# A change to a kernel

A Trainium2 kernel in raw Bass. Each change is traced through the code before it is run; then its result is given, and at the end why.

## The inputs

From the reference program:

~~~python
kernel_name = 'mk_adj_ffn_d1_adj_r2_6849b8'
~~~

The reference program's inputs, by name, type and shape:

~~~text
x: float32 [8, 1024, 128]
adj: int32 [1024, 1024]
L0_gnn_W: float32 [128, 128]
L0_gnn_a: float32 [256, 1]
L0_ffn_Wq_pk: float32 [128, 1024]
L0_ffn_pk_keys: float32 [2, 128, 8, 64]
L0_ffn_Wq: float32 [128, 1024]
L0_ffn_keys_table: float32 [131072, 128]
L0_ffn_values_table: float32 [131072, 128]
L0_ffn_Wo: float32 [1024, 128]
~~~

## The kernel

This version passes the check below. Parts that the changes do not touch are left out, as marked.

~~~python
from contextlib import ExitStack
import concourse.bass as bass
from concourse import mybir
ALU = mybir.AluOpType
ACT = mybir.ActivationFunctionType
F32 = mybir.dt.float32
BF16 = mybir.dt.bfloat16
I32 = mybir.dt.int32
U32 = mybir.dt.uint32
AX_X = mybir.AxisListType.X
P = 128
BATCH = 8
N = 1024
TILES = N // P
HEADS = 8
DK = 64
TOPK = 16
NUM_KV = P * P
# ... lines 19 to 25 stand in the diff
TAKEN = -3e38
STAIRS = [(0, 1, 16), (1, 1, 8), (2, 2, 5), (4, 4, 3), (8, 8, 1)]
CAND = sum(i * j for _, i, j in STAIRS)
def gat_and_product_key_attention(nc, x, adj, W, WT, a, WqpkT, keysT, Wq, table, Wo, out):
    with ExitStack() as ctx:
        def sb(name, shape, dt=F32):
            return ctx.enter_context(nc.sbuf_tensor(name, shape, dt))
        def bank(name, shape):
            return ctx.enter_context(nc.psum_tensor(name, shape, F32))
        def sem(name):
# ... lines 36 to 43 stand in the diff
        w_t = sb("w_t", [P, P])
        a_sb = sb("a_sb", [P, 2])
        a_ext = sb("a_ext", [P, P + 1])
        w_dst = sb("w_dst", [P, P])
# ... lines 48 to 50 left out
        wq_cur = sb("wq_cur", [P, P])
        xin = sb("xin", [P, TILES, P])
        hn = sb("hn", [P, N])
        hnT = sb("hnT", [P, N])
        wh = sb("wh", [P, TILES, P + 1])
        dst = sb("dst", [P, N])
# ... lines 57 to 69 left out
        xt = sb("xt", [P, 2, P])
# ... lines 71 to 73 left out
        cand = sb("cand", [P, 2, CAND])
        cleft = sb("cleft", [P, CAND])
        top = sb("top", [P, TOPK])
# ... lines 77 to 89 stand in the diff
        qT = sb("qT", [P, TILES * P])
        prob = sb("prob", [P, N])
        probT = sb("probT", [P, N])
        oT = sb("oT", [P, P])
        nmax = sb("nmax", [P, 1])
        psum_row = sb("psum_row", [P, 1])
        rz = sb("rz", [P, 1])
        R_MAX, R_M0, R_NM, R_SUM, R_RECIP, R_STD, R_RSTD = range(7)
        ps_sim = bank("ps_sim", [P, 2, KV])
        ps_t = bank("ps_t", [P, 4, P])
        ps_q = bank("ps_q", [P, 4, P])
        ps_s = bank("ps_s", [P, N])
        ps_p = bank("ps_p", [P, 2, 4 * P])
        ps_o = bank("ps_o", [P, 4 * P])
        pw_ps = ps_q[:, 1:3, :].rearrange("p a b -> p (a b)")
        oT_ps = ps_o[:, 0:P]
        y_ps = ps_o[:, P:2 * P]
        wh_ps = ps_o[:, 2 * P:3 * P + 1]
        in_dma = sem("in_dma")
        adj_dma = sem("adj_dma")
        x_dma = sem("x_dma")
        out_dma = sem("out_dma")
        rows_dma = [sem(f"rows_dma{t}") for t in range(UNITS)]
        consts = sem("consts")
# ... lines 114 to 117 left out
        pk_copied = sem("pk_copied")
# ... lines 119 to 124 left out
        hnT_copied = sem("hnT_copied")
        wh_mm = sem("wh_mm")
        wh_copied = sem("wh_copied")
        dst_mm = sem("dst_mm")
        dst_copied = sem("dst_copied")
# ... lines 130 to 132 left out
        g_tp_copied = sem("g_tp_copied")
        g_mm = sem("g_mm")
        g_neg = sem("g_neg")
# ... lines 136 to 138 left out
        g_xn = sem("g_xn")
        g_xnT = sem("g_xnT")
        g_xnT_copied = sem("g_xnT_copied")
        xt_copied = sem("xt_copied")
        sim_mm = sem("sim_mm")
        sim_read = sem("sim_read")
        wq_copied = sem("wq_copied")
        q_mm = sem("q_mm")
        q_copied = sem("q_copied")
        top_ready = sem("top_ready")
        exp_top = sem("exp_top")
        idx_ready = sem("idx_ready")
        rows_summed = sem("rows_summed")
        diag_ready = sem("diag_ready")
        pw_mm = sem("pw_mm")
        k_tp = sem("k_tp")
        k_copied = sem("k_copied")
        s_mm = sem("s_mm")
        max_ready = sem("max_ready")
        p_exp = sem("p_exp")
        p_tp = sem("p_tp")
        p_copied = sem("p_copied")
        o_mm = sem("o_mm")
        o_copied = sem("o_copied")
        y_mm = sem("y_mm")
        y_added = sem("y_added")
# ... lines 165 to 168 left out
        HALVES = [1 + (t >= 4) for t in range(TILES)]
        HALVES_ALL = sum(HALVES)
        def halves(n, t):
            return n * HALVES_ALL + sum(HALVES[:t])
# ... lines 173 to 178 left out
        def _(sp):
# ... lines 180 to 182 left out
            sp.dma_start(a_sb[:], a).then_inc(in_dma, 16)
            sp.dma_start(wpk_t, WqpkT).then_inc(in_dma, 16)
            sp.dma_start(keys_t, keysT).then_inc(in_dma, 16)
            sp.dma_start(wq[:], Wq.rearrange("p (h n) -> p h n", h=HEADS)).then_inc(in_dma, 16)
            sp.dma_start(wo[:], Wo.rearrange("(h p) n -> p h n", p=P)).then_inc(in_dma, 16)
            sp.dma_start(mask[:].bitcast(I32), adj.rearrange("(t p) n -> p t n", p=P)).then_inc(adj_dma, 16)
            def stores(b):
                for t in range(TILES):
                    sp.wait_ge(y_added, b * HEADS * UNITS + (HEADS - 1) * UNITS + t + 1)
                    sp.sem_inc(sp_mark, 1)
                    src = acc[:, bass.ds(b % 2, 1), t * P:(t + 1) * P].rearrange("p o n -> p (o n)")
                    dst_ = out[bass.ds(b, 1), t * P:(t + 1) * P, :].rearrange("o p n -> (o p) n")
                    sp.dma_start(dst_, src).then_inc(out_dma, 16)
            with sp.Fori(0, BATCH - 1) as b:
                sp.wait_ge(g_neg, (b + 1) * TILES)
                sp.wait_ge(g_xn, (b + 1) * TILES)
                sp.sem_inc(sp_mark, 1)
                sp.dma_start(xin[:], x[bass.ds(b + 1, 1)].rearrange("o (t p) d -> (o p) t d", p=P)) \
                    .then_inc(x_dma, 16)
                stores(b)
            stores(BATCH - 1)
            sp.wait_ge(out_dma, BATCH * TILES * 16)
        @block.gpsimd
# ... lines 206 to 212 stand in the diff
            nc.gpsimd.affine_select(out=ident[:], in_=ident[:], compare_op=ALU.not_equal, fill=1.0,
                                    base=0, pattern=[[-1, P]], channel_multiplier=1).then_inc(consts, 1)
            nc.gpsimd.affine_select(out=causal[:], in_=causal[:], compare_op=ALU.is_ge, fill=-BIG,
                                    base=0, pattern=[[-1, P]], channel_multiplier=1).then_inc(consts, 1)
            def gathers(t):
                for k in range(TOPK):
                    pool.indirect_dma_start(
                        out=ring[:, t % RING, k, :], out_offset=None, in_=table,
                        in_offset=bass.IndirectOffsetOnAxis(ap=idx[:, t, k:k + 1], axis=0),
                        bounds_check=HEADS * NUM_KV - 1, oob_is_err=True).then_inc(rows_dma[t], 16)
# ... lines 223 to 236 left out
        def _(act):
            def projection(bn):
                act.wait_ge(hvar, bn + 1)
                nc.scalar.activation(rstd[:], mv[:, :, 1], ACT.Sqrt).then_inc(hstd, 1)
                for c in range(2):
                    act.wait_ge(hn_tp, 2 * bn + c + 1)
                    nc.scalar.copy(hnT[:, c * 512:(c + 1) * 512], ps_p[:, c, :]).then_inc(hnT_copied, 1)
                for t in range(TILES):
                    act.wait_ge(wh_mm, TILES * bn + t + 1)
# ... lines 246 to 265 stand in the diff
                               ps_t[:, 1, :]).then_inc(g_xnT_copied, 1)
            def choose_begin(b, a_unit, t):
                if not isinstance(a_unit, int) or a_unit >= 2:
                    act.wait_ge(q_mm, a_unit - 1)
                act.wait_ge(g_xnT_copied, b * TILES + t + 1)
                act.sem_inc(act_mark, 1)
                nc.scalar.copy(xt[:, t % 2, :],
                               xnT[:, bass.ds(b % 2, 1), t * P:(t + 1) * P].rearrange("p o n -> p (o n)")) \
                    .then_inc(xt_copied, 1)
            def choose_query(a_unit, t):
                act.wait_ge(q_mm, a_unit + 1)
                nc.scalar.mul(qT[:, t * P:(t + 1) * P], ps_q[:, 0, :], float(P) ** -0.5).then_inc(q_copied, 1)
            def choose_softmax(a_unit):
                act.wait_ge(top_ready, a_unit + 1)
                nc.scalar.activation(ew[:], top[:], ACT.Exp, bias=ntop[:, 0:1],
                                     accum_out=ewsum[:, 0:1]).then_inc(exp_top, 1)
            def query_weights(h, heads_done):
                act.wait_ge(q_mm, heads_done * UNITS)
                act.sem_inc(act_mark, 1)
                nc.scalar.copy(wq_cur[:], wq[:, bass.ds(h, 1), :].rearrange("p o n -> p (o n)")) \
# ... lines 286 to 293 stand in the diff
                act.wait_ge(k_tp, n * UNITS + t + 1)
                nc.scalar.copy(kT[:, t * P:(t + 1) * P], ps_t[:, 0, :]).then_inc(k_copied, 1)
            def attend(n, t):
                cols = (t + 1) * P
                act.wait_ge(max_ready, n * UNITS + t + 1)
                nc.scalar.activation(prob[:, 0:cols], ps_s[:, 0:cols], ACT.Exp, bias=nmax[:, 0:1],
                                     accum_out=psum_row[:, 0:1]).then_inc(p_exp, 1)
                for c in range(HALVES[t]):
                    m = min(512, cols - 512 * c)
                    act.wait_ge(p_tp, halves(n, t) + c + 1)
                    nc.scalar.copy(probT[:, c * 512:c * 512 + m], ps_p[:, c, 0:m]).then_inc(p_copied, 1)
                act.wait_ge(o_mm, n * UNITS + t + 1)
                nc.scalar.copy(oT[:], oT_ps).then_inc(o_copied, 1)
            for g in range(4):
                act.wait_ge(pk_mm, g + 1)
                nc.scalar.copy(pk[:].rearrange("p h s n -> p (h s n)")[:, g * 512:(g + 1) * 512],
                               ps_p[:, g % 2, :]).then_inc(pk_copied, 1)
            act.wait_ge(aux_mm, 1)
            nc.scalar.copy(w_ext[:, P:P + 1], wh_ps[:, 0:1]).then_inc(aux_copied, 1)
            nc.scalar.copy(w_dst[:], wh_ps[:, 1:P + 1]).then_inc(aux_copied, 1)
# ... lines 314 to 342 stand in the diff
            last = BATCH - 1
            with act.Fori(0, HEADS - 1) as h:
                head(last, h, last * HEADS + h, False, True)
            head(last, HEADS - 1, BATCH * HEADS - 1, False, False)
# ... lines 347 to 358 stand in the diff
                    ins.then_inc(hn_tp, 1)
                for t in range(TILES):
                    pe.wait_ge(hnT_copied, 2 * bn + t // 4 + 1)
                    if t:
                        pe.wait_ge(wh_copied, TILES * bn + t)
                    else:
                        pe.wait_ge(g_neg, TILES * bn)
                        pe.wait_ge(aux_copied, 2)
# ... lines 367 to 389 stand in the diff
                for j in range(TILES):
# ... lines 391 to 396 stand in the diff
            def similarities(h, a_unit, t):
                pe.wait_ge(xt_copied, a_unit + 1)
                if not isinstance(a_unit, int) or a_unit >= 2:
                    pe.wait_ge(sim_read, a_unit - 1)
                nc.tensor.matmul(ps_sim[:, t % 2, :], xt[:, t % 2, :],
                                 pk[:, bass.ds(h, 1), :, :].rearrange("p o s n -> p (o s n)"),
# ... lines 403 to 409 stand in the diff
            def weigh(n, t):
                u = n * UNITS + t
                pe.wait_ge(rows_dma[t], (n + 1) * TOPK * 16)
                pe.wait_ge(diag_ready, (u + 1) * PE_ROWS)
                pe.wait_ge(rows_summed, u)
                for k in range(PE_ROWS):
                    ins = nc.tensor.matmul(pw_ps, diag[:, k, :], ring[:, t % RING, k, :],
                                           start=(k == 0), stop=(k == PE_ROWS - 1))
                ins.then_inc(pw_mm, 1)
            def scores(n, t):
                u = n * UNITS + t
                pe.wait_ge(rows_summed, u + 1)
                pe.wait_ge(k_copied, u)
                nc.tensor.transpose(ps_t[:, 0, :], kv[:, t, 0:P], ident[:]).then_inc(k_tp, 1)
# ... lines 424 to 431 stand in the diff
                    m = min(512, cols - 512 * c)
                    nc.tensor.matmul(ps_s[:, c * 512:c * 512 + m], q, kT[:, c * 512:c * 512 + m],
                                     start=True, stop=(c < HALVES[t] - 1))
                nc.tensor.matmul(ps_s[:, t * P:cols], ident[:], causal[:], start=False, stop=True) \
                    .then_inc(s_mm, 1)
# ... lines 437 to 448 stand in the diff
                                                  prob[:, j * P:(j + 1) * P], ident[:])
                    ins.then_inc(p_tp, 1)
                pe.wait_ge(o_copied, u)
                pe.wait_ge(p_copied, halves(n, t) + HALVES[t])
                for j in range(t + 1):
                    ins = nc.tensor.matmul(oT_ps, kv[:, j, P:KV], probT[:, j * P:(j + 1) * P],
                                           start=(j == 0), stop=(j == t))
                ins.then_inc(o_mm, 1)
                pe.wait_ge(o_copied, u + 1)
                pe.wait_ge(y_added, u)
                nc.tensor.matmul(y_ps, oT[:], wo[:, bass.ds(h, 1), :].rearrange("p o n -> p (o n)"),
                                 start=True, stop=True).then_inc(y_mm, 1)
            graph_rows = [None]
            pe.wait_ge(in_dma, 7 * 16)
            for g in range(4):
                if g >= 2:
                    pe.wait_ge(pk_copied, g - 1)
                for j in range(4):
                    m = 4 * g + j
                    ins = nc.tensor.matmul(ps_p[:, g % 2, j * P:(j + 1) * P], wpk_t[:, m, :], keys_t[:, m, :],
                                           start=True, stop=True)
                ins.then_inc(pk_mm, 1)
            pe.wait_ge(a_ready, 2)
# ... lines 472 to 498 stand in the diff
            last = BATCH - 1
            with pe.Fori(0, HEADS - 1) as h:
# ... lines 501 to 503 left out
        def _(dve):
            steps = [0]
            def step(ins):
                steps[0] += 1
                ins.then_inc(dve_step, 1)
                return steps[0]
            def after(count):
                dve.wait_ge(dve_step, count)
# ... lines 512 to 515 left out
            def projection(bn):
                dve.wait_ge(x_dma, 16 * (bn + 1))
                for t in range(TILES):
                    c = step(nc.vector.bn_stats(stat[:, t, :], xin[:, t, :]))
                after(c)
                for t in range(TILES):
                    c = step(nc.vector.bn_aggr(mv[:, t, :], stat[:, t, :]))
                after(c)
                nc.vector.tensor_scalar(mv[:, :, 1], mv[:, :, 1], EPS, None, ALU.add).then_inc(hvar, 1)
                dve.wait_ge(hstd, bn + 1)
                c = step(nc.vector.reciprocal(rstd[:], rstd[:]))
                after(c)
                dve.wait_ge(g_mm, TILES * bn)
# ... lines 529 to 536 stand in the diff
                dve.wait_ge(g_exp, g)
                c = step(nc.vector.tensor_tensor(edge[:], dst[:], m, ALU.add))
# ... lines 539 to 547 left out
                after(c1)
                c1 = step(nc.vector.tensor_scalar(row[:, R_NM:R_NM + 1], row[:, R_M0:R_M0 + 1], -1.0, None, ALU.mult))
# ... lines 550 to 555 stand in the diff
                dve.wait_ge(g_mm, g + 1)
                c = step(nc.vector.tensor_scalar(hp[:], wh_ps[:, 0:P], row[:, R_RECIP:R_RECIP + 1], None, ALU.mult))
                after(c)
                nc.vector.tensor_scalar(hneg[:], hp[:], 0.0, None, ALU.min).then_inc(g_neg, 1)
                xrow = xin[:, bass.ds(it, 1), :].rearrange("p o n -> p (o n)")
# ... lines 561 to 566 stand in the diff
                after(c)
                c = step(nc.vector.bn_stats(gstat[:], x1[:]))
                if not first:
                    dve.wait_ge(out_dma, 16 * TILES * (bn - 1))
                c1 = step(nc.vector.tensor_scalar(
                    acc[:, bass.ds(bn % 2, 1), bass.ds(it * P, P)].rearrange("p o n -> p (o n)"),
                    x1[:], 0.0, None, ALU.add))
                after(c)
# ... lines 575 to 580 stand in the diff
                dve.wait_ge(g_xnT, g)
                nc.vector.tensor_scalar(xn[:], x1[:], gmv[:, 0:1], row[:, R_RSTD:R_RSTD + 1],
                                        ALU.subtract, ALU.mult).then_inc(g_xn, 1)
            row_sum = [0]
            def add_row(n, t, k):
# ... lines 586 to 601 stand in the diff
                sim = [ps_sim[:, t % 2, s * P:(s + 1) * P] for s in range(2)]
                dve.wait_ge(sim_mm, a_unit + 1)
                dve.sem_inc(dve_mark, 1)
                m = [step(nc.vector.max(side[:, s, 0, 0:8], sim[s])) for s in range(2)]
                for s in range(2):
                    after(m[s])
                    m[s] = step(nc.vector.match_replace(left[:, s, :], side[:, s, 0, 0:8], sim[s], TAKEN))
                for s in range(2):
                    step(nc.vector.max_index(sidx[:, s, 0:8], side[:, s, 0, 0:8], sim[s]))
                for s in range(2):
                    after(m[s])
                    m[s] = step(nc.vector.max(side[:, s, 0, 8:16], left[:, s, :]))
                for s in range(2):
                    after(m[s])
                    m[s] = step(nc.vector.max_index(sidx[:, s, 8:16], side[:, s, 0, 8:16], left[:, s, :]))
                after(m[0])
                hrow = head_row[:, bass.ds(h, 1)]
                c = step(nc.vector.tensor_scalar(side[:, 0, 1, :], sidx[:, 0, :], hrow, None, ALU.add))
                after(m[1])
                nc.vector.tensor_scalar(side[:, 1, 1, :], sidx[:, 1, :], float(P), None, ALU.mult) \
                    .then_inc(sim_read, 1)
                return c
            def choose_sums(n, t, a_unit, c, add):
# ... lines 625 to 637 left out
                c = step(nc.vector.max(top[:, 0:8], cand[:, 0, :]))
                add(n, t, PE_ROWS + 3)
# ... lines 640 to 674 stand in the diff
            dve.wait_ge(in_dma, 7 * 16)
            nc.vector.tensor_copy(a_ext[:, 0:1], a_sb[:, 0:1]).then_inc(a_ready, 1)
            nc.vector.tensor_copy(a_ext[:, 1:P + 1], a_sb[:, 1:2].broadcast_to([P, P])).then_inc(a_ready, 1)
            projection(0)
            dve.wait_ge(adj_dma, 16)
            for t in range(TILES):
# ... lines 681 to 688 stand in the diff
            clear_steps()
            def row_max(n, t):
                dve.wait_ge(s_mm, n * UNITS + t + 1)
                nc.vector.tensor_reduce(nmax[:], ps_s[:, 0:(t + 1) * P], AX_X, ALU.max, negate=True) \
                    .then_inc(max_ready, 1)
            def add_head(b, n, t):
                u = n * UNITS + t
                dve.wait_ge(p_exp, u + 1)
                c = step(nc.vector.reciprocal(rz[:], psum_row[:]))
                after(c)
                dve.wait_ge(y_mm, u + 1)
# ... lines 700 to 729 stand in the diff
                    head(b, h, b * HEADS + h, True, True)
            last = BATCH - 1
# ... lines 732 to 734 left out
def kernel(x, adj, L0_gnn_W, L0_gnn_a, L0_ffn_Wq_pk, L0_ffn_pk_keys, L0_ffn_Wq, L0_ffn_keys_table,
# ... lines 736 to 741 left out
    ins = {
# ... lines 743 to 758 left out
~~~

## The check

Each version is built for the chip and then run in the instruction-level simulator with its race detector on. The run must end, and the outputs must be finite and agree with the reference within bounds. A version can fail by a data race, a semaphore race, a deadlock, NaN or inf, wrong values, a read of memory that it has not written, or a refusal by the build. The simulator fills memory that was never written with NaN and refuses most reads of bytes that still belong to an earlier tile.

## Change 1, to the kernel above

~~~diff
--- before.py
+++ after.py
@@ -19,7 +19,7 @@
 KV = 2 * P
 RING = 4
 UNITS = TILES
-PE_ROWS = 6
+PE_ROWS = 8
 EPS = 1e-5
 ALPHA = 0.2
 BIG = 1e30
@@ -36,8 +36,8 @@
             return ctx.enter_context(nc.semaphore(name))
         ident = sb("ident", [P, P])
         causal = sb("causal", [P, P])
-        rank_u = sb("rank_u", [P, CAND], U32)
-        rank = sb("rank", [P, CAND], BF16)
+        rank_u = sb("rank_u", [P, CAND, TOPK], U32)
+        rank = sb("rank", [P, CAND, TOPK], BF16)
         head_row = sb("head_row", [P, HEADS])
         mask = sb("mask", [P, TILES, N])
         w_ext = sb("w_ext", [P, P + 1])
@@ -77,13 +77,14 @@
         ntop = sb("ntop", [P, 1])
         pos = sb("pos", [P, TOPK], U32)
         posb = sb("posb", [P, TOPK], BF16)
-        is_at = sb("is_at", [P, TOPK, CAND], BF16)
-        hot = sb("hot", [P, TOPK, CAND])
+        is_at = sb("is_at", [P, CAND, TOPK], BF16)
+        hot = sb("hot", [P, CAND, TOPK])
         ew = sb("ew", [P, TOPK])
         ewsum = sb("ewsum", [P, 2])
         wgt = sb("wgt", [P, UNITS, TOPK])
         idx = sb("idx", [P, UNITS, TOPK], U32)
         ring = sb("ring", [P, RING, TOPK, KV])
+        part = sb("part", [P, KV])
         kv = sb("kv", [P, TILES, KV])
         diag = sb("diag", [P, PE_ROWS, P])
         kT = sb("kT", [P, TILES * P])
@@ -206,7 +207,7 @@
         def _(pool):
             nc.gpsimd.memset(ident[:], 0.0).then_inc(consts, 1)
             nc.gpsimd.memset(causal[:], 0.0).then_inc(consts, 1)
-            nc.gpsimd.iota(rank_u[:], pattern=[[1, CAND]], base=0, channel_multiplier=0).then_inc(consts, 1)
+            nc.gpsimd.iota(rank_u[:], pattern=[[1, CAND], [0, TOPK]], base=0, channel_multiplier=0).then_inc(consts, 1)
             for h in range(HEADS):
                 nc.gpsimd.memset(head_row[:, h:h + 1], float(h * NUM_KV)).then_inc(consts, 1)
             pool.wait_ge(consts, 3 + HEADS)
@@ -246,20 +247,22 @@
                     nc.scalar.copy(wh[:, t, :], wh_ps).then_inc(wh_copied, 1)
                 for c in range(2):
                     act.wait_ge(dst_mm, 2 * bn + c + 1)
-                    nc.scalar.copy(dst[:, c * 512:(c + 1) * 512], ps_s[:, c * 512:(c + 1) * 512]) \
-                        .then_inc(dst_copied, 1)
-            def graph_row(bn, it):
-                g = bn * TILES + it
+                    nc.scalar.copy(dst[:, c * 512:(c + 1) * 512], ps_p[:, c, :]).then_inc(dst_copied, 1)
+            def graph_exp(g):
                 act.wait_ge(g_edge, g + 1)
                 nc.scalar.activation(hn[:], edge[:], ACT.Exp, bias=row[:, R_NM:R_NM + 1],
                                      accum_out=row[:, R_SUM:R_SUM + 1]).then_inc(g_exp, 1)
+            def graph_copy(g):
                 for c in range(2):
                     act.wait_ge(g_tp, 2 * g + c + 1)
                     nc.scalar.copy(hnT[:, c * 512:(c + 1) * 512], ps_p[:, c, :]).then_inc(g_tp_copied, 1)
+            def graph_elu(g):
                 act.wait_ge(g_neg, g + 1)
                 nc.scalar.activation(hneg[:], hneg[:], ACT.Exp).then_inc(g_elu, 1)
+            def graph_sqrt(g):
                 act.wait_ge(g_var, g + 1)
                 nc.scalar.activation(row[:, R_STD:R_STD + 1], row[:, R_STD:R_STD + 1], ACT.Sqrt).then_inc(g_std, 1)
+            def graph_keep(bn, it, g):
                 act.wait_ge(g_xnT, g + 1)
                 act.sem_inc(act_mark, 1)
                 nc.scalar.copy(xnT[:, bass.ds(bn % 2, 1), bass.ds(it * P, P)].rearrange("p o n -> p (o n)"),
@@ -286,8 +289,7 @@
                     .then_inc(wq_copied, 1)
             def diagonals(n, t):
                 act.wait_ge(pw_mm, n * UNITS + t)
-                if t == 0:
-                    act.wait_ge(idx_ready, (n + 1) * UNITS)
+                act.wait_ge(idx_ready, n * UNITS + t + 1)
                 for k in range(PE_ROWS):
                     nc.scalar.mul(diag[:, k, :], ident[:], wgt[:, t, k:k + 1]).then_inc(diag_ready, 1)
             def attend_begin(n, t):
@@ -314,29 +316,61 @@
             act.wait_ge(in_dma, 7 * 16)
             nc.scalar.copy(wq_cur[:], wq[:, 0, :]).then_inc(wq_copied, 1)
             projection(0)
+            graph_exp(0)
+            graph_copy(0)
             for it in range(TILES):
-                graph_row(0, it)
+                graph_elu(it)
+                if it < TILES - 1:
+                    graph_exp(it + 1)
+                graph_sqrt(it)
+                graph_keep(0, it, it)
+                if it < TILES - 1:
+                    graph_copy(it + 1)
                 choose_begin(0, it, it)
+                choose_softmax(it)
                 choose_query(it, it)
-                choose_softmax(it)
-            def head(b, h, n, graph, ahead):
-                if ahead:
+            choose_begin(0, UNITS, 0)
+            diagonals(0, 0)
+            query_weights(1, 1)
+            def head(b, h, n, graph, ahead, first=False):
+                if ahead and not first:
                     query_weights((h + 1) % HEADS, n + 1)
                 for t in range(UNITS):
-                    if t == 4 and graph:
-                        graph_row(b + 1, h)
-                    if ahead:
-                        choose_begin(b + (h + 1) // HEADS, (n + 1) * UNITS + t, t)
-                    diagonals(n, t)
+                    if graph:
+                        g = n + TILES
+                        if t == 1:
+                            graph_exp(g)
+                        if t == 2:
+                            graph_copy(g)
+                        if t == 4:
+                            graph_elu(g)
+                        if t == 5:
+                            graph_sqrt(g)
+                        if t == 6:
+                            graph_keep(b + 1, h, g)
                     if t:
                         attend(n, t - 1)
+                    elif not first:
+                        attend(n - 1, UNITS - 1)
+                    if t < UNITS - 1:
+                        diagonals(n, t + 1)
+                    elif ahead:
+                        diagonals(n + 1, 0)
                     if ahead:
+                        t1 = (t + 1) % UNITS
+                        n1 = n + 1 + (t + 1) // UNITS
+                        choose_begin(n1 // HEADS if graph else BATCH - 1, n1 * UNITS + t1, t1)
                         choose_softmax((n + 1) * UNITS + t)
                     attend_begin(n, t)
                     if ahead:
                         choose_query((n + 1) * UNITS + t, t)
-                attend(n, UNITS - 1)
-            with act.Fori(0, BATCH - 1) as b:
+                if not ahead:
+                    attend(n, UNITS - 1)
+            projection(1)
+            head(0, 0, 0, True, True, True)
+            with act.Fori(1, HEADS) as h:
+                head(0, h, h, True, True)
+            with act.Fori(1, BATCH - 1) as b:
                 projection(b + 1)
                 with act.Fori(0, HEADS) as h:
                     head(b, h, b * HEADS + h, True, True)
@@ -347,12 +381,14 @@
         @block.tensor
         def _(pe):
             def projection(bn):
+                if not isinstance(bn, int):
+                    pe.wait_ge(p_copied, halves((bn - 1) * HEADS, 0) - HALVES[-1])
+                elif bn:
+                    pe.wait_ge(g_tp_copied, 2 * TILES)
+                else:
+                    pe.wait_ge(pk_copied, 4)
                 for c in range(2):
                     pe.wait_ge(hn_ready, TILES * bn + 4 * c + 4)
-                    if not isinstance(bn, int):
-                        pe.wait_ge(p_copied, (bn - 1) * HEADS * HALVES_ALL)
-                    else:
-                        pe.wait_ge(pk_copied, 4)
                     for j in range(4):
                         t = 4 * c + j
                         ins = nc.tensor.transpose(ps_p[:, c, j * P:(j + 1) * P], hn[:, t * P:(t + 1) * P], ident[:])
@@ -367,23 +403,16 @@
                     nc.tensor.matmul(wh_ps, hnT[:, t * P:(t + 1) * P], w_ext[:], start=True, stop=True) \
                         .then_inc(wh_mm, 1)
                 for c in range(2):
-                    if not isinstance(bn, int):
-                        pe.wait_ge(p_exp, (bn - 1) * HEADS * UNITS)
-                    nc.tensor.matmul(ps_s[:, c * 512:(c + 1) * 512], w_dst[:], hnT[:, c * 512:(c + 1) * 512],
+                    nc.tensor.matmul(ps_p[:, c, :], w_dst[:], hnT[:, c * 512:(c + 1) * 512],
                                      start=True, stop=True).then_inc(dst_mm, 1)
-            def graph_row(bn, it, n_before):
-                g = bn * TILES + it
+            def graph_transposes(g):
                 pe.wait_ge(g_exp, g + 1)
-                if n_before is None:
-                    pe.wait_ge(hnT_copied, 2)
-                    pe.wait_ge(g_tp_copied, 2 * g)
-                else:
-                    pe.wait_ge(p_copied, halves(n_before, 3))
                 for c in range(2):
                     for j in range(4):
                         t = 4 * c + j
                         ins = nc.tensor.transpose(ps_p[:, c, j * P:(j + 1) * P], hn[:, t * P:(t + 1) * P], ident[:])
                     ins.then_inc(g_tp, 1)
+            def graph_sum(bn, g):
                 pe.wait_ge(wh_copied, TILES * (bn + 1))
                 pe.wait_ge(g_neg, g)
                 pe.wait_ge(g_tp_copied, 2 * g + 2)
@@ -391,6 +420,7 @@
                     ins = nc.tensor.matmul(wh_ps[:, 0:P], hnT[:, j * P:(j + 1) * P], wh[:, j, 0:P],
                                            start=(j == 0), stop=(j == TILES - 1))
                 ins.then_inc(g_mm, 1)
+            def graph_turn(g):
                 pe.wait_ge(g_xn, g + 1)
                 pe.wait_ge(g_xnT_copied, g)
                 nc.tensor.transpose(ps_t[:, 1, :], xn[:], ident[:]).then_inc(g_xnT, 1)
@@ -403,7 +433,7 @@
                                  start=True, stop=True).then_inc(sim_mm, 1)
             def query(a_unit, t):
                 pe.wait_ge(q_copied, a_unit)
-                pe.wait_ge(wq_copied, (a_unit - t) // UNITS + 1 if isinstance(a_unit, int) else heads_made[0])
+                pe.wait_ge(wq_copied, heads_made[0])
                 nc.tensor.matmul(ps_q[:, 0, :], wq_cur[:], xt[:, t % 2, :], start=True, stop=True) \
                     .then_inc(q_mm, 1)
             heads_made = [1]
@@ -424,8 +454,6 @@
                 pe.wait_ge(k_copied, u + 1)
                 pe.wait_ge(q_copied, u + 1)
                 pe.wait_ge(p_exp, u)
-                if t == 0:
-                    pe.wait_ge(dst_copied, batch_made[0] * 2)
                 q = qT[:, t * P:(t + 1) * P]
                 cols = (t + 1) * P
                 for c in range(HALVES[t]):
@@ -437,12 +465,13 @@
             batch_made = [1]
             def attend(h, n, t, graph):
                 u = n * UNITS + t
+                first_unit = isinstance(u, int) and u == 0
                 pe.wait_ge(p_exp, u + 1)
                 pe.wait_ge(p_copied, halves(n, t))
-                if t == 3 and graph:
+                if t == 1 and graph:
                     pe.wait_ge(g_tp_copied, graph_rows[0] * 2)
-                if t == 0:
-                    pe.wait_ge(hnT_copied, batch_made[0] * 2)
+                if t == UNITS - 1 or first_unit:
+                    pe.wait_ge(dst_copied, batch_made[0] * 2)
                 for c in range(HALVES[t]):
                     for j in range(4 * c, min(4 * c + 4, t + 1)):
                         ins = nc.tensor.transpose(ps_p[:, c, (j % 4) * P:(j % 4 + 1) * P],
@@ -472,27 +501,50 @@
             nc.tensor.matmul(wh_ps, w_t[:], a_ext[:], start=True, stop=True).then_inc(aux_mm, 1)
             pe.wait_ge(consts, 5 + HEADS)
             projection(0)
+            pe.wait_ge(dst_copied, 2)
+            graph_transposes(0)
+            graph_sum(0, 0)
             for it in range(TILES):
-                graph_row(0, it, None)
+                if it < TILES - 1:
+                    pe.wait_ge(g_tp_copied, 2 * it + 2)
+                    graph_transposes(it + 1)
+                graph_turn(it)
                 similarities(0, it, it)
                 query(it, it)
-            def head(b, h, n, graph, ahead):
+                if it < TILES - 1:
+                    graph_sum(0, it + 1)
+            similarities(1, UNITS, 0)
+            def head(b, h, n, graph, ahead, first=False):
                 heads_made[0] = n + 2
                 batch_made[0] = b + 2 if graph else BATCH
+                graph_rows[0] = n + TILES + 1
                 for t in range(UNITS):
-                    if t == 4 and graph:
-                        graph_row(b + 1, h, n)
-                        graph_rows[0] = n + TILES + 1
-                    if ahead:
-                        similarities((h + 1) % HEADS, (n + 1) * UNITS + t, t)
                     weigh(n, t)
+                    if graph:
+                        if t == 2:
+                            pe.wait_ge(p_copied, halves(n, 1))
+                            graph_transposes(n + TILES)
+                        if t == 3:
+                            graph_sum(b + 1, n + TILES)
+                        if t == 6:
+                            graph_turn(n + TILES)
                     if t:
                         attend(h, n, t - 1, graph)
+                    elif not first:
+                        attend((h + HEADS - 1) % HEADS, n - 1, UNITS - 1, graph)
                     scores(n, t)
                     if ahead:
                         query((n + 1) * UNITS + t, t)
-                attend(h, n, UNITS - 1, graph)
-            with pe.Fori(0, BATCH - 1) as b:
+                        t1 = (t + 1) % UNITS
+                        n1 = n + 1 + (t + 1) // UNITS
+                        similarities(n1 % HEADS, n1 * UNITS + t1, t1)
+                if not ahead:
+                    attend(h, n, UNITS - 1, graph)
+            projection(1)
+            head(0, 0, 0, True, True, True)
+            with pe.Fori(1, HEADS) as h:
+                head(0, h, h, True, True)
+            with pe.Fori(1, BATCH - 1) as b:
                 projection(b + 1)
                 with pe.Fori(0, HEADS) as h:
                     head(b, h, b * HEADS + h, True, True)
@@ -529,8 +581,7 @@
                 for t in range(TILES):
                     nc.vector.tensor_scalar(hn[:, t * P:(t + 1) * P], xin[:, t, :], mv[:, t, 0:1],
                                             rstd[:, t:t + 1], ALU.subtract, ALU.mult).then_inc(hn_ready, 1)
-            def graph_row(bn, it, first):
-                g = bn * TILES + it
+            def graph_edges(bn, it, g):
                 src = wh[:, bass.ds(it, 1), P:P + 1].rearrange("p o n -> p (o n)")
                 m = mask[:, bass.ds(it, 1), :].rearrange("p o n -> p (o n)")
                 dve.wait_ge(dst_copied, 2 * bn + 2)
@@ -550,6 +601,7 @@
                 after(c1)
                 nc.vector.scalar_tensor_tensor(out=edge[:], in0=edge[:], scalar=ALPHA, in1=edge[:],
                                                op0=ALU.mult, op1=ALU.max).then_inc(g_edge, 1)
+            def graph_elu(it, g):
                 dve.wait_ge(g_exp, g + 1)
                 c = step(nc.vector.reciprocal(row[:, R_RECIP:R_RECIP + 1], row[:, R_SUM:R_SUM + 1]))
                 after(c)
@@ -561,6 +613,7 @@
                 c = step(nc.vector.scalar_tensor_tensor(out=x1[:], in0=hp[:], scalar=0.0, in1=xrow,
                                                         op0=ALU.max, op1=ALU.add))
                 after(c)
+            def graph_out(bn, it, g, first):
                 dve.wait_ge(g_elu, g + 1)
                 c = step(nc.vector.scalar_tensor_tensor(out=x1[:], in0=hneg[:], scalar=-1.0, in1=x1[:],
                                                         op0=ALU.add, op1=ALU.add))
@@ -575,6 +628,7 @@
                 c = step(nc.vector.bn_aggr(gmv[:], gstat[:]))
                 after(c)
                 nc.vector.tensor_scalar(row[:, R_STD:R_STD + 1], gmv[:, 1:2], EPS, None, ALU.add).then_inc(g_var, 1)
+            def graph_norm(g):
                 dve.wait_ge(g_std, g + 1)
                 c = step(nc.vector.reciprocal(row[:, R_RSTD:R_RSTD + 1], row[:, R_STD:R_STD + 1]))
                 after(c)
@@ -586,16 +640,17 @@
                 w = wgt[:, t, k:k + 1]
                 rows = ring[:, t % RING, k, :]
                 if k == PE_ROWS:
-                    dve.wait_ge(pw_mm, n * UNITS + t + 1)
-                else:
-                    after(row_sum[0])
-                ins = nc.vector.scalar_tensor_tensor(out=kv[:, t, :], in0=rows, scalar=w,
-                                                     in1=pw_ps if k == PE_ROWS else kv[:, t, :],
-                                                     op0=ALU.mult, op1=ALU.add)
-                if k < TOPK - 1:
-                    row_sum[0] = step(ins)
-                else:
-                    ins.then_inc(rows_summed, 1)
+                    row_sum[0] = step(nc.vector.tensor_scalar(part[:], rows, w, None, ALU.mult))
+                    return
+                after(row_sum[0])
+                row_sum[0] = step(nc.vector.scalar_tensor_tensor(out=part[:], in0=rows, scalar=w, in1=part[:],
+                                                                 op0=ALU.mult, op1=ALU.add))
+            def sum_rows(n, t):
+                dve.wait_ge(pw_mm, n * UNITS + t + 1)
+                if t == 0:
+                    dve.wait_ge(o_mm, n * UNITS)
+                after(row_sum[0])
+                nc.vector.tensor_tensor(kv[:, t, :], part[:], pw_ps, ALU.add).then_inc(rows_summed, 1)
             def no_row(n, t, k):
                 pass
             def choose_sets(h, t, a_unit):
@@ -640,35 +695,31 @@
                 after(c)
                 c = step(nc.vector.match_replace(cleft[:], top[:, 0:8], cand[:, 0, :], TAKEN))
                 step(nc.vector.max_index(pos[:, 0:8], top[:, 0:8], cand[:, 0, :]))
-                add(n, t, PE_ROWS + 4 + 0)
+                add(n, t, PE_ROWS + 4)
                 after(c)
                 c = step(nc.vector.max(top[:, 8:16], cleft[:]))
-                add(n, t, PE_ROWS + 4 + 1)
+                add(n, t, PE_ROWS + 5)
                 after(c)
                 nc.vector.tensor_scalar(ntop[:], top[:, 0:1], -1.0, None, ALU.mult).then_inc(top_ready, 1)
                 c = step(nc.vector.max_index(pos[:, 8:16], top[:, 8:16], cleft[:]))
-                add(n, t, PE_ROWS + 4 + 2)
+                add(n, t, PE_ROWS + 6)
                 after(c)
                 c = step(nc.vector.tensor_copy(posb[:], pos[:]))
-                add(n, t, PE_ROWS + 4 + 3)
-                after(c)
-                c = step(nc.vector.tensor_tensor(
-                    is_at[:], rank[:].unsqueeze(1).broadcast_to([P, TOPK, CAND]),
-                    posb[:].unsqueeze(2).broadcast_to([P, TOPK, CAND]), ALU.is_equal))
-                add(n, t, PE_ROWS + 4 + 4)
-                add(n, t, PE_ROWS + 4 + 5)
-                return c
+                add(n, t, PE_ROWS + 7)
+                after(c)
+                return step(nc.vector.tensor_tensor(
+                    is_at[:], rank[:], posb[:].unsqueeze(1).broadcast_to([P, CAND, TOPK]), ALU.is_equal))
             def choose_rows(t, a_unit, c):
                 after(c)
                 c = step(nc.vector.tensor_tensor(hot[:], is_at[:],
-                                                 cand[:, 1:2, :].broadcast_to([P, TOPK, CAND]), ALU.mult))
+                                                 cand[:, 1, :].unsqueeze(2).broadcast_to([P, CAND, TOPK]), ALU.mult))
                 dve.wait_ge(exp_top, a_unit + 1)
                 c1 = step(nc.vector.reciprocal(ewsum[:, 1:2], ewsum[:, 0:1]))
                 after(c1)
                 step(nc.vector.tensor_scalar(wgt[:, t, :], ew[:], ewsum[:, 1:2], None, ALU.mult))
                 after(c)
                 with nc.allow_low_precision("row numbers, whole and under 2**24"):
-                    nc.vector.tensor_reduce(idx[:, t, :], hot[:], AX_X, ALU.add).then_inc(idx_ready, 1)
+                    nc.vector.tensor_reduce(idx[:, t, :], hot[:].rearrange("p c k -> p k c"), AX_X, ALU.add).then_inc(idx_ready, 1)
             dve.wait_ge(consts, 5 + HEADS)
             step(nc.vector.tensor_copy(rank[:], rank_u[:]))
             step(nc.vector.memset(row[:], 0.0))
@@ -681,8 +732,13 @@
                 c = step(nc.vector.tensor_scalar(mask[:, t, :], mask[:, t, :].bitcast(I32), 0, -BIG,
                                                  ALU.is_le, ALU.mult))
             after(c)
+            graph_edges(0, 0, 0)
             for it in range(TILES):
-                graph_row(0, it, True)
+                graph_elu(it, it)
+                if it < TILES - 1:
+                    graph_edges(0, it + 1, it + 1)
+                graph_out(0, it, it, True)
+                graph_norm(it)
                 c = choose_sets(0, it, it)
                 c = choose_sums(0, it, it, c, no_row)
                 choose_rows(it, it, c)
@@ -700,30 +756,47 @@
                 place = acc[:, bass.ds(b % 2, 1), t * P:(t + 1) * P].rearrange("p o n -> p (o n)")
                 nc.vector.scalar_tensor_tensor(out=place, in0=y_ps, scalar=rz[:, 0:1], in1=place,
                                                op0=ALU.mult, op1=ALU.add).then_inc(y_added, 1)
-            def head(b, h, n, graph, ahead):
+            def head(b, h, n, graph, ahead, first=False):
                 for t in range(UNITS):
-                    u = n * UNITS + t
-                    if t == 4 and graph:
-                        graph_row(b + 1, h, False)
+                    a_unit = (n + 1) * UNITS + t
+                    if ahead:
+                        c = choose_sets((h + 1) % HEADS, t, a_unit)
                     if t:
                         row_max(n, t - 1)
+                    elif not first:
+                        row_max(n - 1, UNITS - 1)
+                    dve.wait_ge(rows_dma[t], (n + 1) * TOPK * 16)
                     if ahead:
-                        c = choose_sets((h + 1) % HEADS, t, (n + 1) * UNITS + t)
-                    dve.wait_ge(rows_dma[t], (n + 1) * TOPK * 16)
-                    if t == 0:
-                        dve.wait_ge(o_mm, u)
-                    if ahead:
-                        c = choose_sums(n, t, (n + 1) * UNITS + t, c, add_row)
-                        choose_rows(t, (n + 1) * UNITS + t, c)
+                        c = choose_sums(n, t, a_unit, c, add_row)
+                        sum_rows(n, t)
+                        choose_rows(t, a_unit, c)
                     else:
                         for k in range(PE_ROWS, TOPK):
                             add_row(n, t, k)
+                        sum_rows(n, t)
                     if t:
                         add_head(b, n, t - 1)
-                row_max(n, UNITS - 1)
-                add_head(b, n, UNITS - 1)
+                    elif not first:
+                        add_head((n - 1) // HEADS, n - 1, UNITS - 1)
+                    if graph:
+                        g = n + TILES
+                        if t == 0:
+                            graph_edges(b + 1, h, g)
+                        if t == 3:
+                            graph_elu(h, g)
+                        if t == 4:
+                            graph_out(b + 1, h, g, first)
+                        if t == 5:
+                            graph_norm(g)
+                if not ahead:
+                    row_max(n, UNITS - 1)
+                    add_head(b, n, UNITS - 1)
                 clear_steps()
-            with dve.Fori(0, BATCH - 1) as b:
+            projection(1)
+            head(0, 0, 0, True, True, True)
+            with dve.Fori(1, HEADS) as h:
+                head(0, h, h, True, True)
+            with dve.Fori(1, BATCH - 1) as b:
                 projection(b + 1)
                 clear_steps()
                 with dve.Fori(0, HEADS) as h:
~~~

### Trace

1. The diff, hunk by hunk.
 - `PE_ROWS` goes from 6 to 8. `rank_u`, `rank`, `is_at` and `hot` become `[P, CAND, TOPK]`. `part` is new and `diag` grows.
 - Pool: the iota gets pattern `[[1, CAND], [0, TOPK]]`.
 - ACT: `graph_row` splits into five parts, `dst` is copied from `ps_p`, `diagonals` waits per unit, and the prologue and head are reordered. Unit 7 of a head is attended in slot 0 of the next.
 - PE: the projection's `dst` matmul goes to `ps_p`, with new `p_copied` waits. The graph parts are spread over slots 2, 3 and 6, and similarities run one unit ahead.
 - DVE: the graph parts go to slots 0, 3, 4 and 5. `part` plus `sum_rows` replaces the chain in `kv`. `add_head` of unit 7 is deferred, and `projection(1)` and head 0 are peeled.
 - No hunk touches the SP block.

2. Shapes and space. CAND = 16+8+10+12+8 = 54. `rank_u` becomes 3456 bytes and `rank` 1728, `part` adds 1024 and `diag` adds 1024, about 6.9 KB of growth per partition. The full total needs left-out declarations, so it cannot be formed. The largest printed buffers are `ring` 65536 and `mask` 32768; the sum that can be guessed stays near 200 KiB. Nothing printed makes it overflow.

3. Rank layout. `rank[p, c, k] = c` by the zero-step pattern, compared with `posb` broadcast over c. `hot` is multiplied by `cand[:, 1, :].unsqueeze(2)` and reduced over c through `"p c k -> p k c"`. This gives idx[k] as the sum over c, as before. Low precision is allowed around the reduce. Operands are in SBUF and legal.

4. Row coverage. PE sums k = 0..7. DVE starts `part` at k == 8 and adds 9..15; the printed adds are PE_ROWS+3..7, and 0..2 lie in left-out lines 625-637. `sum_rows` waits `pw_mm` at u+1 and then writes `kv` with one PSUM operand. `wgt[:, t, :]` is overwritten by `choose_rows` after `sum_rows`, and `pw_mm` implies that the diagonals were already read. This holds.

5. `kv` reuse in slot 0: does `dve.wait_ge(o_mm, n * UNITS)` block forever, now that `attend(n-1, 7)` runs in slot 0 of head n? DVE issues `row_max(n - 1, UNITS - 1)` first, so ACT can make `p_exp`. PE runs `weigh(n, 0)` and then the attend, whose `y_added` wait of n*8-1 was met by `add_head(n-1, 6)`. No cycle inside the slot.

6. `ps_p` in the projection. PE waits `halves((bn - 1) * HEADS, 0) - HALVES[-1]`, every half except the two of the deferred unit 7. The deferred attend then waits `dst_copied` at `batch_made[0] * 2` on `t == UNITS - 1`. The order is consistent.

7. `ps_t`: slot 6 writes `ps_t[:, 1, :]`, then `scores(n, 6)` writes `ps_t[:, 0, :]`. Is ACT still reading? `attend(n, 5)` on PE waits a `p_exp` that ACT issues after `graph_keep`. The Trainium skill's PSUM page states that ScalarE's queue is strict FIFO, so this closes.

8. `ps_q` bank: `weigh(n, t)` writes columns 1 and 2 of the bank whose column 0 `choose_query` of slot t-1 reads. Its waits are `rows_dma`, `diag_ready` at (u+1)*8 and `rows_summed` at u. ACT now issues `diagonals(n, t)` before that `choose_query`, and the `xt_copied` wait of the similarities is also met before it. Nothing orders the two accesses. The Trainium skill's PSUM page says that two engines in one bank and quadrant collide even at disjoint columns. The bytes differ, and whether the accesses overlap in time depends on the similarity matmul's length against the ACT copy. This is a possible collision.

9. `ps_o` bank: `graph_sum` in slot 3 writes `wh_ps`, while DVE reads `y_ps` in `add_head(n, 1)` at the end of slot 2. `weigh(n, 3)` waits `rows_summed` at n*8+3, which `sum_rows(n, 2)` makes before `add_head(n, 1)`. No printed `y_added` wait that covers `add_head(n, 1)` stands before `graph_sum`. This is a second possible collision.

10. Deferred `add_head` against SP. SP iteration 0 waits for `g_neg` and `g_xn` at 8, loads x[1], and then runs `stores(0)`. For t = 7 it waits `b * HEADS * UNITS + (HEADS - 1) * UNITS + t + 1` = 0+56+7+1 = 64 on `y_added`. Only after that does iteration 1 load x[2].

11. Who makes the 64th `y_added`? Head 0 is `first` and adds units 0..6, giving 7. Each head n = 1..7 adds unit 7 of head n-1 in its slot 0 and then its own units 0..6. After head 7 the count is 7 + 7*8 = 63. The 64th is `add_head((n - 1) // HEADS, n - 1, UNITS - 1)` with n = 8, in slot 0 of the first head of batch 1.

12. What stands before it on DVE? `with dve.Fori(1, BATCH - 1) as b: projection(b + 1)` runs first. With b = 1 this is `projection(2)`, which opens with `dve.wait_ge(x_dma, 16 * (bn + 1))` = 48. The load of x[0] must be in left-out lines 180-182; it gives 16, since `projection(0)` needs 16 and iteration 0 adds the x[1] that `projection(1)` waits for at 32. The 48 comes from iteration 1's load of x[2], behind `stores(0)`.

13. The cycle: DVE at `x_dma` 48 waits for SP iteration 1; SP waits at `y_added` 64; that increment sits on DVE's in-order stream behind the `x_dma` wait. PE also stops in `projection(2)` at `hn_ready`, and ACT at `hvar`. No other printed instruction increments `y_added`.

14. Could the earlier version have met this? There `add_head(b, n, UNITS - 1)` closed each head, so `y_added` reached 64 before the next projection. The moved call is what opens the cycle.

15. Batch 0 on the way. `projection(1)` needs x[1] with `x_dma` at 32, and iteration 0's load stands before `stores(0)`, so heads 0..7 can run. `graph_out` waits `out_dma` at 16*8*(1-1) = 0. The run therefore reaches the end of head 7 and stops there.

16. Weighing. The cycle between SP and DVE is certain on every schedule and needs no unusual timing. The bank overlaps of steps 8 and 9 come earlier in the run but are only possible, since they touch disjoint bytes and depend on timing or on how strictly the detector treats a bank. The forecast is a hang at the start of batch 1, with a PSUM race as the alternative.

Verdict before the run: it deadlocks (chance of passing: 3 in 100).

### Result

The version failed with a data race.

~~~text
PsumBankConflict: PSUM bank conflict (core 0): Activation READ(ps_q) and the earlier PE WRITE(ps_q) both use PSUM bank 2, partitions 0-31, and nothing orders them: the earlier instruction is PE instruction #227 and engine Activation is only synchronized with PE instructions through #218.
Prior Instruction I-3307 :  PE Matmult out=[dt.float32@ps_q_set+128:[[512, 128], [1, 256]]] in=[dt.float32@ring_set+5888:[[16384, 128], [1, 256]], dt.float32@diag_set+896:[[1024, 128], [1, 128]]] start_tensor_calc=False stop_tensor_calc=True tile_size=(128, 128) tile_position=(0, 0)  update:S[pw_mm]++1
Current Instruction I-1356 : ACT Activation wait:S[q_mm]>=9 out=[dt.float32@qT_set:[[1024, 128], [1, 128]]] in=[dt.float32@ps_q_set:[[512, 128], [1, 128]], 0, 0.08838834764831845, 0] func=ActivationFunctionType.Identity  update:S[q_copied]++1
~~~

## Trying a fix

Step 8 found it: PE #227 is `weigh(0, 1)` at k = 7, and the `q_mm` >= 9 read is `choose_query(8, 0)`; ACT knows PE only through #218, its `query`. `weigh` needs a `q_copied` wait. Step 9's bank and the cycle of steps 10-13 are mended too.

~~~diff
--- before.py
+++ after.py
@@ -188,6 +188,14 @@
             sp.dma_start(wo[:], Wo.rearrange("(h p) n -> p h n", p=P)).then_inc(in_dma, 16)
             sp.dma_start(mask[:].bitcast(I32), adj.rearrange("(t p) n -> p t n", p=P)).then_inc(adj_dma, 16)
-            def stores(b):
+            def load(bn):
+                sp.wait_ge(g_neg, bn * TILES)
+                sp.wait_ge(g_xn, bn * TILES)
+                sp.sem_inc(sp_mark, 1)
+                sp.dma_start(xin[:], x[bass.ds(bn, 1)].rearrange("o (t p) d -> (o p) t d", p=P)) \
+                    .then_inc(x_dma, 16)
+            def stores(b, ahead):
                 for t in range(TILES):
+                    if t == TILES - 1 and ahead:
+                        load(b + 2)
                     sp.wait_ge(y_added, b * HEADS * UNITS + (HEADS - 1) * UNITS + t + 1)
                     sp.sem_inc(sp_mark, 1)
@@ -195,12 +203,9 @@
                     dst_ = out[bass.ds(b, 1), t * P:(t + 1) * P, :].rearrange("o p n -> (o p) n")
                     sp.dma_start(dst_, src).then_inc(out_dma, 16)
-            with sp.Fori(0, BATCH - 1) as b:
-                sp.wait_ge(g_neg, (b + 1) * TILES)
-                sp.wait_ge(g_xn, (b + 1) * TILES)
-                sp.sem_inc(sp_mark, 1)
-                sp.dma_start(xin[:], x[bass.ds(b + 1, 1)].rearrange("o (t p) d -> (o p) t d", p=P)) \
-                    .then_inc(x_dma, 16)
-                stores(b)
-            stores(BATCH - 1)
+            load(1)
+            with sp.Fori(0, BATCH - 2) as b:
+                stores(b, True)
+            stores(BATCH - 2, False)
+            stores(BATCH - 1, False)
             sp.wait_ge(out_dma, BATCH * TILES * 16)
         @block.gpsimd
@@ -520,4 +525,5 @@
                 graph_rows[0] = n + TILES + 1
                 for t in range(UNITS):
+                    pe.wait_ge(q_copied, (n + 1) * UNITS + (t if ahead else 0))
                     weigh(n, t)
                     if graph:
@@ -526,4 +532,5 @@
                             graph_transposes(n + TILES)
                         if t == 3:
+                            pe.wait_ge(y_added, n * UNITS + 2)
                             graph_sum(b + 1, n + TILES)
                         if t == 6:
~~~

`weigh` now follows the last `choose_query`; without `ahead` the count stays at (n + 1) * UNITS, so the last head cannot wait forever. `graph_sum` follows `add_head(n, 1)`. SP loads the next x before the store of unit 7, after 63 of a batch's 64 `y_added`, and store order and `out_dma` counts stay. The awaited work comes in earlier slots, so no new cycle shows. Left-out Pool waits remain the main risk. Chance of passing: 77 in 100.

The patched version passed the check.

The run confirms that the three mended places together pass the check; it proves no hunk alone, and the patched version was not run on a chip. The `q_copied` wait cures the race. It gives up the overlap of `weigh(n, t + 1)` with the previous slot's `choose_query` and keeps the rest of the change. By the code, moving ACT's `diagonals` call behind `choose_query` would give the same order.

## Why change 1 failed

The rule is the one on the Trainium skill's PSUM page: two engines in one bank and quadrant at once collide even at disjoint columns. The checker asks for an order between them. In the kernel before change 1 `diagonals(n, t)` stood behind the previous slot's `choose_query` on ACT, so the `diag_ready` wait also covered that read. Change 1 put `diagonals` ahead of that `choose_query`, and no other wait took over the order. A chip could therefore raise the error and read wrong data whenever the two overlap.

The trace in hindsight. Step 8 found this very pair and its cause, then closed as "a possible collision" and left "whether the accesses overlap in time" to the length of a matmul against that of a copy. The race detector asks for an order, and step 8 had itself shown none. Step 16 repeated the error: it ranked the missing order as merely possible and put the later hang first. The pair occurs in head 0, between ACT's slot 0 and PE's slot 1; the hang could only come at `projection(2)`, after eight heads. So the last sentence of step 15 is false for this run, which the check stopped in head 0.

The cycle of steps 10 to 13 recounts correctly, but no run showed it, since the race ended the check. The patched version lacks it: `load(b + 2)` now stands before the store of unit 7.

Step 9's `ps_o` overlap also holds in the printed waits, and no run showed it either. The patched version orders it with a `y_added` wait before `graph_sum`.

To carry over. When work is moved earlier on one engine's queue, list the reads and writes that its semaphore used to cover in the same PSUM bank and quadrant, other tiles included. A pair of accesses from two engines left there without an order is a race for this checker, whatever the timing, and it counts at the first place it occurs.
